# A change to a kernel

A Trainium2 kernel in raw Bass. Each change is traced through the code before it is run; then its result is given, and at the end why.

## The inputs

From the reference program:

~~~python
kernel_name = 'mk_decoder_postln_d1_seqx_r8_62f7e4'
~~~

The reference program's inputs, by name, type and shape:

~~~text
x: float32 [32, 128, 128]
ctx_1024: float32 [32, 128, 128]
mask_BxS2_ik1: int32 [32, 128]
L0_attn_ln1_g: float32 [128]
L0_attn_ln1_b: float32 [128]
L0_attn_ln2_g: float32 [128]
L0_attn_ln2_b: float32 [128]
L0_attn_ln3_g: float32 [128]
L0_attn_ln3_b: float32 [128]
L0_attn_w_pot: float32 [128, 2]
L0_attn_b_pot: float32 [2]
L0_attn_w_bk: float32 [2, 128]
L0_attn_b_bk: float32 [128]
L0_attn_w_qkv: float32 [128, 1536]
L0_attn_b_qkv: float32 [1536]
L0_attn_w_out: float32 [512, 128]
L0_attn_b_out: float32 [128]
L0_attn_w_ff1: float32 [128, 512]
L0_attn_b_ff1: float32 [512]
L0_attn_w_ff2: float32 [512, 128]
L0_attn_b_ff2: float32 [128]
L0_xattn_Wq: float32 [128, 128]
L0_xattn_bq: float32 [128]
L0_xattn_Wk: float32 [128, 128]
L0_xattn_bk: float32 [128]
L0_xattn_Wv: float32 [128, 128]
L0_xattn_bv: float32 [128]
L0_xattn_Wo: float32 [128, 128]
L0_xattn_bo: float32 [128]
L0_ffn_Wr: float32 [8, 128]
L0_ffn_W1: float32 [8, 512, 128]
L0_ffn_b1: float32 [8, 512]
L0_ffn_W2: float32 [8, 128, 512]
L0_ffn_b2: float32 [8, 128]
~~~

## The kernel

This version passes the check below. Parts that the changes do not touch are left out, as marked.

~~~python
from contextlib import ExitStack
import numpy as np
import concourse.bass as bass
from concourse import mybir
F32 = mybir.dt.float32
BF16 = mybir.dt.bfloat16
U32 = mybir.dt.uint32
F32R = mybir.dt.float32r
I32 = mybir.dt.int32
ALU = mybir.AluOpType
ACT = mybir.ActivationFunctionType
AX = mybir.AxisListType
P = 128
SEQS = 32
T = 4
G = SEQS // T
# ... lines 17 to 24 left out
TOPK = 2
TILES = SEQS * TOPK + EXP - 1
# ... lines 27 to 30 left out
PADS = EXP + TILES - SEQS * TOPK
REGION = (SEQS + TILES - SEQS * TOPK + 1) * P
# ... lines 33 to 54 left out
NB = 8
# ... lines 56 to 60 left out
BANK_FIRST.update((name, BANK[name]) for name in ("kf", "cv", "xh3T"))
# ... lines 62 to 68 left out
def bass_decoder(nc, A):
    ctx = ExitStack()
    with ctx:
        def sb(name, shape, dt=F32):
            return ctx.enter_context(nc.sbuf_tensor(name, shape, dt))
        def sem(name):
            return ctx.enter_context(nc.semaphore(name))
        bank = [ctx.enter_context(nc.psum_tensor(f"bank{n}", [P, 512], F32)) for n in range(NB)]
        x_all = sb("x_all", [P, SEQS + 2 * T, P])
        ident = sb("ident", [P, P])
        antid = sb("antid", [P, P])
        tri = sb("tri", [P, P])
        after = sb("after", [P, P])
# ... lines 82 to 124 left out
        xb_rows = [sb(f"xb_rows{k}", [P, T, RW]) for k in range(TOPK)]
        home_all = sb("home_all", [P, SEQS, TOPK], U32)
# ... lines 127 to 161 left out
        S = sb("S", [2 * SEQS, CN + 1, 4])
# ... lines 163 to 190 left out
        stats, mv, vare, rstd = (
            [sb(f"{name}_{n}", [P, T] + dims) for n in range(4)]
            for name, dims in (("stats", [6]), ("mv", [2]), ("vare", []), ("rstd", [])))
# ... lines 194 to 206 left out
        cT = [sb(f"cT{n}", [P, XC, P]) for n in range(2)]
        rsum = sb("rsum", [P, T, XH])
        cx = sb("cx", [P, T, XH, XD])
        cxT = sb("cxT", [P, GT])
        xb = xb_rows[0][:, :, 0:P]
        top8 = sb("top8", [P, T, 8])
        lg = sb("lg", [P, T, EXP])
        top_i = sb("top_i", [P, T, 8], U32)
        top_f = sb("top_f", [P, T, TOPK])
        onehot = sb("onehot", [P, T, TOPK, EXP], BF16)
        chosen = sb("chosen", [P, T, EXP], BF16)
        below = sb("below", [P, T])
        ratio = sb("ratio", [P, T])
        wsum, wrec = sb("wsum", [P, T]), sb("wrec", [P, T])
        places = sb("places", [P, T, EXP])
        picked = sb("picked", [P, T, TOPK, EXP])
        slot_f = sb("slot_f", [P, T, TOPK])
        slot_u = sb("slot_u", [P, T, TOPK], U32)
        rows_sb = v_sb[:, :, :].rearrange("p t n -> p (t n)")[:, 0:ROWS * RW].rearrange("p (r n) -> p r n", n=RW)
        xt = [rows_sb[:, n, 0:P] for n in range(ROWS)]
        tag = [rows_sb[:, n, P:RW] for n in range(ROWS)]
        xtT = [xnT[:, n * P:(n + 1) * P] for n in range(2)]
        w1c = [qT[:, :, :].rearrange("p a n -> p (a n)")[:, n * (FF + FC):(n + 1) * (FF + FC)]
               for n in range(2)]
        hx = [hT[:, :, n * P:(n + 1) * P] for n in range(2)]
        ysb = [xa[:, n, :] for n in range(UNROLL)]
        begun, begun_w = (kT[0:1, n, 0:(EXP - 1) * TILES].rearrange("p (e j) -> p e j", e=EXP - 1)
                          for n in range(2))
# ... lines 235 to 240 stand in the diff
            for name, dims in (("mvc", [2]), ("varec", []), ("rstdc", []), ("shiftc", [])))
        own = [xab[:, n, :] for n in range(UNROLL)]
        rest_ctx, ctx = ctx, ctx.enter_context(ExitStack())
        qr, kr = sb("qr", [P, XC, GT], F32R), sb("kr", [P, XC, GT], F32R)
        ctx.close()
        ctx = rest_ctx
        w2_t = sb("w2_t", [P, EXP, FC, P])
        full = [sem(f"bank{n}_full") for n in range(NB)]
        free = [sem(f"bank{n}_drained") for n in range(NB)]
        pre_loaded = sem("pre_loaded")
        pot_loaded = sem("pot_loaded")
        xT_loaded = [sem(f"xT_loaded{q}") for q in range(4)]
        ones_ready = sem("ones_ready")
        experts_loaded = sem("experts_loaded")
        x_loaded = [sem(f"x_loaded{q}") for q in range(4)]
        weights_loaded = sem("weights_loaded")
        ctx_loaded = sem("ctx_loaded")
        mask_loaded, maskb_ready = sem("mask_loaded"), sem("maskb_ready")
        pool_const = sem("pool_const")
        wpotg_ready, wpotc_ready = sem("wpotg_ready"), sem("wpotc_ready")
        wmean_mm, potbias_mm, potbias_ready = sem("wmean_mm"), sem("potbias_mm"), sem("potbias_ready")
        lnb_ready, cols_ready = sem("lnb_ready"), sem("cols_ready")
        bn1_ready, mv1_ready, vare1_ready, rstd1_ready = (
            sem("bn1_ready"), sem("mv1_ready"), sem("vare1_ready"), sem("rstd1_ready"))
        zpos_mm, zlink = sem("zpos_mm"), sem("zlink")
        z_ready, zln_ready, gamma_ready = sem("z_ready"), sem("zln_ready"), sem("gamma_ready")
        abs_done, exp_done = sem("abs_done"), sem("exp_done")
        drow_mm, scan_link, frac_ready, den_mm, green_ready = (
            sem("drow_mm"), sem("scan_link"), sem("frac_ready"), sem("den_mm"), sem("green_ready"))
        folded = sem("folded")
        bias_mm, bias_ready = sem("bias_mm"), sem("bias_ready")
        xbk_ready = sem("xbk_ready")
        x1_part = sem("x1_part")
        cumg_ready = sem("cumg_ready")
        sum_ready, bn_ready, mv_ready, vare_ready, rstd_ready, xn_ready = (
            [sem(f"{name}{n}") for n in range(4)]
            for name in ("sum_ready", "bn_ready", "mv_ready", "vare_ready", "rstd_ready", "xn_ready"))
        w2_loaded = sem("w2_loaded")
        rows_issued, rows_landed = sem("rows_issued"), sem("rows_landed")
        x1b_ready, xf_ready, xsum_ready, xab_ready = (
            sem("x1b_ready"), sem("xf_ready"), sem("xsum_ready"), sem("xab_ready"))
        high_ready = sem("high_ready")
        rsum_ready = sem("rsum_ready")
        below_ready, ratio_ready, route_link = sem("below_ready"), sem("ratio_ready"), sem("route_link")
        places_ready = sem("places_ready")
        chosen_ready, slot_ready = sem("chosen_ready"), sem("slot_ready")
        xb_copied = sem("xb_copied")
        scattered, xb_free = sem("scattered"), sem("xb_free")
        table_link, table_ready = sem("table_link"), sem("table_ready")
        padded, ends_ready = sem("padded"), sem("ends_ready")
        x_in = [sem(f"x_in{n}") for n in range(ROWS)]
        y_out = [sem(f"y_out{n}") for n in range(UNROLL)]
        turned, turned_copied = sem("turned"), sem("turned_copied")
        w1_in, h_mm, gelu_done, y_mm, y_added = (
            sem("w1_in"), sem("h_mm"), sem("gelu_done"), sem("y_mm"), sem("y_added"))
# ... lines 296 to 301 stand in the diff
            sem("rstdc_ready"), sem("outc_ready"))
        stored = [sem(f"stored{n}") for n in range(2)]
        dve_held, pool_held, sp_held = sem("dve_held"), sem("pool_held"), sem("sp_held")
        own_ready, y_drained = sem("own_ready"), sem("y_drained")
        LN3, LN2, LNA, LNB = range(4)
        xs = nc.dram_tensor("expert_in", (EXP * REGION + GT * TOPK, RW), F32, kind="Internal").ap()
        ys = nc.dram_tensor("expert_out", (SEQS * P * TOPK + PADS * P, P), F32, kind="Internal").ap()
        def nth(g, name):
            b = bank_of(g, name)
            if g is None:
                return NTH_FIRST[name]
            return g * PER_GROUP[b] + (FIRST[b] + (NTH_LAST if isinstance(g, int) else NTH)[name])
        def take(pe, g, name):
            b = bank_of(g, name)
            pe.wait_ge(free[b], nth(g, name) + 1)
            return bank[b]
        def filled(eng, g, name):
            b = bank_of(g, name)
            eng.wait_ge(full[b], nth(g, name) + 1)
            return bank[b]
        def drained(eng, g, name):
            eng.wait_ge(free[bank_of(g, name)], nth(g, name) + 2)
        def settled(eng, g, name):
            b = BANK[name]
            assert PER_GROUP[b] - NTH[name] == FIRST[b] - NTH_FIRST[name]
            eng.wait_ge(free[b], g * PER_GROUP[b] + (NTH_FIRST[name] + 2))
        def pad(eng, experts):
            for e in experts:
                n_pad = 1 if e < EXP - 1 else TILES - SEQS * TOPK + 1
# ... lines 331 to 336 stand in the diff
        POT_LOADS = [
            (w_pot[:, :], A["w_pot"]), (ln1_g[:, :], A["ln1_g"]), (ln1_b[:, :], A["ln1_b"]),
            (b_pot[:, :], A["b_pot"]),
        ]
        PRE_LOADS = [
            (ident[:, :], A["ident"]), (antid[:, :], A["antid"]), (fold_id[:, :], A["fold_id"]),
            (b_bk_bc[:, :], A["b_bk"].broadcast_to([P, P])), (tri[:, :], A["tri"]),
        ]
        LOADS = [
            (after[:, :], A["after"]), (future[:, :], A["future"]),
            (pos_only[:, :], A["pos_only"]),
            (ln2_g[:, :], A["ln2_g"]), (ln2_b[:, :], A["ln2_b"]),
            (ln3_g[:, :], A["ln3_g"]), (ln3_b[:, :], A["ln3_b"]),
            (w_bk_bc[:, 0, :], A["w_bk"][0:1, :].broadcast_to([P, P])),
            (w_bk_bc[:, 1, :], A["w_bk"][1:2, :].broadcast_to([P, P])),
            (w_qkv[:, :], A["w_qkv"]), (b_qk[:, :], A["b_qk"]), (b_v_row[:, :], A["b_v"]),
            (w_out[:, :, :], A["w_out"]), (b_out_bc[:, :], A["b_out"].broadcast_to([P, P])),
            (w_ff1[:, :], A["w_ff1"]), (b_ff1[:, :], A["b_ff1"]), (w_ff2[:, :, :], A["w_ff2"]),
            (b_ff2_bc[:, :], A["b_ff2"].broadcast_to([P, P])),
            (wq_t[:, :], A["wq_t"]), (wk_t[:, :], A["wk_t"]),
            (bq_col[:, :], A["bq"]), (bk_col[:, :], A["bk"]),
            (q_ones[:, :], A["q_ones"]), (k_ones[:, :], A["k_ones"]),
            (place[:, :, :], A["place"]),
            (wv_t[:, :], A["wv_t"]), (wo_t[:, :], A["wo_t"]), (bv_col[:, :], A["bv"]),
            (bo_row[:, :], A["bo"]), (wr_t[:, :], A["wr_t"]),
            (iota_e[:, :], A["iota_e"].broadcast_to([P, EXP])), (iota_t[:, :], A["iota_t"]),
            (home_all[:, :, :], A["home"]),
            (slot_u[:, :, :], A["no_slot"]),
# ... lines 365 to 371 left out
        def _(sp):
            for q in range(4):
                part = slice(q * 2 * GT, (q + 1) * 2 * GT)
                sp.dma_start(x_all[:, 8 * q:8 * q + 8, :],
                             A["x"][:, 8 * q:8 * q + 8, :]).then_inc(x_loaded[q], 16)
                sp.dma_start(xT_all[:, part], A["xT"][:, part]).then_inc(xT_loaded[q], 16)
            for dst, src in PRE_LOADS:
                sp.dma_start(dst, src).then_inc(pre_loaded, 16)
            for dst, src in LOADS:
                sp.dma_start(dst, src).then_inc(weights_loaded, 16)
            def load_mask(at):
                sp.dma_start(mask_i[0:P:32, :], A["mask"][:, bass.ds(at, GT)].broadcast_to([4, GT])
                             ).then_inc(mask_loaded, 16)
            sp.wait_ge(green_ready, 1)
            def load_context(at):
                sp.dma_start(ctxT[:, :], A["ctxT"][:, bass.ds(at, GT)]).then_inc(ctx_loaded, 16)
                load_mask(at)
            load_context(0)
            with sp.Fori(0, G - 1) as g:
                filled(sp, g, f"ks{XC - 1}")
                load_context(g * GT + GT)
                sp.wait_ge(scattered, g * (16 * T * TOPK) + 16 * T * TOPK)
                sp.sem_inc(xb_free, 1)
            sp.wait_ge(scattered, 16 * SEQS * TOPK)
            sp.sem_inc(xb_free, 1)
            filled(sp, G - 1, "st3i3")
            drained(sp, G - 1, "mT3")
            sp.dma_start(w2_t[:, :, :, :], A["w2_t"]).then_inc(w2_loaded, 16)
            def row_of(j):
                return sp.value_load(tab[0:1, 1, j:j + 1], min_val=0, max_val=EXP * REGION - P)
            def row_in(j, row):
                if j == 0:
                    sp.wait_ge(padded, 16 * EXP)
                    sp.wait_ge(scattered, 16 * (SEQS + T) * TOPK)
                    sp.sem_inc(rows_landed, 1)
                if j >= ROWS:
                    sp.wait_ge(y_out[j % UNROLL], 16 * ((j - ROWS) // UNROLL + 1))
                    sp.sem_inc(sp_held, 1)
                sp.dma_start(rows_sb[:, j % ROWS, :], xs[bass.ds(row, P), :]).then_inc(x_in[j % ROWS], 16)
            sp.wait_ge(ends_ready, 1)
            pad(sp, range(0, EXP, 2))
            sp.wait_ge(table_ready, 1)
            early = [row_of(j) for j in range(4)]
            for j in range(TILES):
                row_in(j, early[j] if j < 4 else row_of(j))
            for n in range(UNROLL):
                sp.wait_ge(y_out[n], 16 * len(range(n, TILES, UNROLL)))
            both = ys[0:SEQS * P * TOPK, :].rearrange("(p s k) n -> p s (k n)", p=P, k=TOPK)
            def rows_back(g, first, last):
                return sp.dma_start(two_rows[g][:, first:last, :, :].rearrange("p t k n -> p t (k n)"),
# ... lines 422 to 428 stand in the diff
                sp.sem_inc(sp_held, 1)
                if g + 1 == G:
                    sp.wait_ge(rest_out, 1)
                sp.dma_start(A["out"][:, g * T:g * T + T, :], acc[g][:, :, :]).then_inc(stored[g % 2], 16)
            for n in range(2):
                sp.wait_ge(stored[n], 16 * (G // 2))
        @block.scalar
        def _(act):
            for dst, src in POT_LOADS:
                act.dma_start(dst, src).then_inc(pot_loaded, 16)
            act.wait_ge(z_ready, 1)
            nc.scalar.activation(zabs[:, :], zpot[:, 1, :], ACT.Abs).then_inc(abs_done, 1)
            act.wait_ge(abs_done, 1)
            nc.scalar.activation(zln[:, :], zabs[:, :], ACT.Exp, scale=-1.0).then_inc(exp_done, 1)
            act.wait_ge(exp_done, 1)
            nc.scalar.activation(zabs[:, :], zln[:, :], ACT.Ln, bias=1.0).then_inc(zln_ready, 1)
            act.wait_ge(weights_loaded, 16 * len(LOADS))
            act.wait_ge(ones_ready, 2)
            nc.scalar.activation(lnb_cols[:, 1, :], ones[:, :], ACT.Copy, scale=ln2_b[:, 0:1]).then_inc(cols_ready, 1)
            nc.scalar.activation(lnb_cols[:, 2, :], ones[:, :], ACT.Copy, scale=bv_col[:, 0:1]).then_inc(cols_ready, 1)
            for dst, src in EXPERT_LOADS:
                act.dma_start(dst, src).then_inc(experts_loaded, 16)
            nc.scalar.activation(w_out[:, :, :], w_out[:, :, :], ACT.Copy, scale=ETA).then_inc(folded, 1)
            nc.scalar.activation(wq_t[:, :], wq_t[:, :], ACT.Copy, scale=XSCALE).then_inc(folded, 1)
            nc.scalar.activation(place_r[:, :, :], place[:, :, :], ACT.Copy).then_inc(folded, 1)
            nc.scalar.activation(ident_b[:, :], ident[:, :], ACT.Copy).then_inc(folded, 1)
            nc.scalar.activation(future_b[:, :], future[:, :], ACT.Copy).then_inc(folded, 1)
            nc.scalar.activation(pos_only_b[:, :], pos_only[:, :], ACT.Copy).then_inc(folded, 1)
            nc.scalar.activation(tri_b[:, :], tri[:, :], ACT.Copy).then_inc(folded, 1)
# ... lines 458 to 467 left out
            def queries(g, p):
                drain(g, f"q{p}", qT[:, p, :], ACT.Identity, bias=bg_qk[:, p:p + 1])
            def high_part(g, name, bias):
                b = filled(act, g, name)
                nc.scalar.activation(high[:, :], b[:, :], ACT.Identity, bias=bias).then_inc(high_ready, 1)
# ... lines 473 to 476 left out
            def keys(g, p):
                drain(g, f"k{p}", kT[:, p, :], ACT.Identity, bias=bg_qk[:, PAIRS + p:PAIRS + p + 1])
            def heb_copy(g, t):
                drain(g, f"hpv{t}", hebT[t % 2][:, :, :].rearrange("p a n -> p (a n)"))
            def placed_keys(g, c):
                b = filled(act, g, f"ks{c}")
                nc.scalar.activation(kr[:, c, :], b[:, :], ACT.Identity, bias=k_ones[:, c:c + 1]
                                     ).then_inc(free[bank_of(g, f"ks{c}")], 1)
            def placed_queries(g, c):
                b = filled(act, g, f"qs{c}")
                nc.scalar.activation(qr[:, c, :], b[:, :], ACT.Identity, bias=q_ones[:, c:c + 1]
# ... lines 488 to 548 left out
                act.wait_ge(xn_ready[LNB], ln_nth(g, T - 1) + 1)
                nc.scalar.activation(xb_rows[1][:, :, 0:P], xb[:, :, :], ACT.Copy).then_inc(xb_copied, 1)
                act.wait_ge(below_ready, g + 1)
                nc.scalar.activation(ratio[:, :], below[:, :], ACT.Exp).then_inc(ratio_ready, 1)
                if not last:
                    drain(g, "xh3T", xnT[:, :])
                    keys_high(g)
                    context_values(g)
            with act.Fori(0, G - 1) as g:
                group(g)
            group(G - 1, True)
            act.wait_ge(ends_ready, 1)
            pad(act, range(EXP - 1, 0, -2))
            act.sem_inc(gelu_done, 2)
            def gelu(j):
                act.wait_ge(h_mm, j + 1 + 2)
                act.wait_ge(y_mm, j + 1)
                for c in range(FC):
                    ins = nc.scalar.activation(hx[j % 2][:, c, :], bank[2 + j % 2][:, c * P:(c + 1) * P], ACT.Gelu,
                                               bias=w1c[j % 2][:, FF + c:FF + c + 1])
                ins.then_inc(gelu_done, 1)
            def own_rows(j):
                act.wait_ge(x_in[j % ROWS], 16 * (j // ROWS + 1))
                nc.scalar.activation(own[j % UNROLL], xt[j % ROWS], ACT.Copy,
                                     scale=tag[j % ROWS][:, OWN - P:OWN - P + 1]).then_inc(own_ready, 1)
            act.sem_inc(own_ready, UNROLL)
            for j in range(TILES):
                gelu(j)
                own_rows(j)
# ... lines 578 to 584 stand in the diff
                last_norm(g)
        @block.gpsimd
        def _(pool):
            nc.gpsimd.memset(ones[:, :], 1.0).then_inc(ones_ready, 1)
            nc.gpsimd.memset(mean_w[:, :], 1.0 / P).then_inc(ones_ready, 1)
            nc.gpsimd.memset(minus_half[:, :], -0.5).then_inc(pool_const, 1)
            nc.gpsimd.memset(Y[:, 0:2, :, :, :], 0.0).then_inc(pool_const, 1)
            nc.gpsimd.memset(S[:, 0, :], 0.0).then_inc(pool_const, 1)
            nc.gpsimd.memset(vpad[:, :, :, :], 0.0).then_inc(pool_const, 1)
            nc.gpsimd.memset(ones_b[:, :], 1.0).then_inc(pool_const, 1)
            for k in range(TOPK):
                nc.gpsimd.memset(xb_rows[k][:, :, :], 0.0).then_inc(pool_const, 1)
            for n in range(2):
                nc.gpsimd.memset(negmax[n][:, :, :], 0.0).then_inc(pool_const, 1)
            nc.gpsimd.memset(mask_i[:, :], 0).then_inc(pool_const, 1)
            pool.wait_ge(pool_const, 10)
            nc.gpsimd.memset(Y[:, 0, 0, 0, :], 1.0).then_inc(pool_const, 1)
            nc.gpsimd.memset(Y[:, 1, 1, 0, :], 1.0).then_inc(pool_const, 1)
            nc.gpsimd.memset(S[:, 0, 2:3], 1.0).then_inc(pool_const, 1)
            nc.gpsimd.memset(vpad[:, :, :, XD:XD + 1], 1.0).then_inc(pool_const, 1)
            nc.gpsimd.memset(xb_rows[0][:, :, OWN:OWN + 1], 1.0).then_inc(pool_const, 1)
            for q in range(4):
                part = slice(8 * q, 8 * q + 8)
                pool.wait_ge(mv1_ready, q + 1)
                nc.gpsimd.tensor_scalar(rstd1[:, part], mv1[:, part, 1], EPS, None, ALU.add).then_inc(vare1_ready, 1)
                pool.wait_ge(vare1_ready, q + 1)
                nc.gpsimd.tensor_tensor(rstd1[:, part], rstd1[:, part], minus_half[:, part], ALU.pow
                                        ).then_inc(rstd1_ready, 1)
            nc.gpsimd.memset(x_all[:, SEQS:, :], 0.0).then_inc(folded, 1)
            def ln_scale(stage, k, t, n=1):
                last = ln_nth(k, t + n)
                pool.wait_ge(mv_ready[stage], last)
                pool.sem_inc(pool_held, 1)
# ... lines 618 to 630 left out
            def masks(k):
                pool.wait_ge(mask_loaded, k * 16 + 16)
                pool.sem_inc(pool_held, 1)
                nc.gpsimd.tensor_copy(mask_b[:, :], mask_i[:, :]).then_inc(maskb_ready, 1)
            def heb_residual(k, first=False):
                pool.wait_ge(sum_ready[LN2], ln_nth(k, T))
                if not first:
                    pool.wait_ge(sum_ready[LN3], ln_nth(k, 0))
                pool.sem_inc(pool_held, 1)
# ... lines 640 to 646 left out
            def group_sum(k):
                pool.wait_ge(xf_ready, k + 1)
                pool.wait_ge(sum_ready[LN3], ln_nth(k, T))
                pool.sem_inc(pool_held, 1)
                nc.gpsimd.tensor_tensor(xsum[:, :, :], xf[:, :, :], xheb[:, :, :], ALU.add
                                        ).then_inc(xsum_ready, 1)
            def row_out(t):
                for k in range(TOPK):
# ... lines 655 to 657 left out
            def rows_out():
                for t in range(T):
                    row_out(t)
                    pool.sem_inc(rows_issued, 1)
# ... lines 662 to 681 left out
            def group(g, last=False):
# ... lines 683 to 717 left out
                pool.sem_inc(pool_held, 1)
            with pool.Fori(0, G - 1) as g:
                group(g)
            group(G - 1, True)
            rows_out()
            def results_out(j):
                pool.wait_ge(y_added, j + 1 + 2)
                pool.sem_inc(pool_held, 1)
# ... lines 726 to 730 left out
            def last_scale(g):
                pool.wait_ge(mvc_ready, g * T + T)
                pool.sem_inc(pool_held, 1)
# ... lines 734 to 738 left out
            for g in range(G):
                last_scale(g)
        @block.vector
        def _(dve):
            nc.vector.memset(gamma[:, SEQS:], 0.0).then_inc(scan_link, 1)
            nc.vector.memset(green[:, :, SEQS:], 0.0).then_inc(scan_link, 1)
            def first_stats(q):
                dve.wait_ge(x_loaded[q], 16)
                for n in range(8 * q, 8 * q + 8):
                    nc.vector.bn_stats(st1[:, n, :], x_all[:, n, :]).then_inc(bn1_ready, 1)
# ... lines 749 to 762 left out
            nc.vector.tensor_tensor(w_potc[:, :], w_potg[:, :], bank[2][:, 0:2], ALU.subtract
# ... lines 764 to 767 left out
            nc.vector.tensor_copy(pot_bias[:, :], bank[3][:, 0:2]).then_inc(potbias_ready, 1)
# ... lines 769 to 775 left out
            nc.vector.tensor_tensor(
                zpot[:, :, :], bank[4][:, 0:2 * SEQS].rearrange("p (s a) -> p a s", a=2),
# ... lines 778 to 803 left out
            link(nc.vector.tensor_copy(d_row[:, :, :].rearrange("p a n -> p (a n)"), bank[5][0:rows, 0:2 * P]))
# ... lines 805 to 864 left out
            nc.vector.tensor_scalar(neg_id[:, :], ident[0:SEQS, 0:SEQS], -1.0, None, ALU.mult
# ... lines 866 to 869 left out
            nc.vector.tensor_tensor(bg_qk[:, :], bank[7][:, 0:2 * PAIRS], b_qk[:, :], ALU.add
                                    ).then_inc(bias_ready, 1)
            dve.wait_ge(bias_mm, 2)
            nc.vector.tensor_copy(bg_v[:, :], bank[2][:, :]).then_inc(bias_ready, 1)
            dve.wait_ge(bias_mm, 3)
            nc.vector.tensor_tensor(bg_ff1[:, :], bank[3][:, 0:FC], b_ff1[:, :], ALU.add).then_inc(bias_ready, 1)
            dve.wait_ge(bias_mm, 4)
            nc.vector.tensor_copy(bo_bc[:, :], bank[4][:, 0:P]).then_inc(bias_ready, 1)
            dve.wait_ge(den_mm, 1)
            link(nc.vector.tensor_copy(den[:, :, :].rearrange("p a s -> p (a s)"), bank[6][:, 0:2 * SEQS]))
# ... lines 880 to 886 left out
            def ln_stats(stage, k, t, src):
                dve.wait_ge(sum_ready[stage], ln_nth(k, t) + 1)
                nc.vector.bn_stats(stats[stage][:, t, :], src).then_inc(bn_ready[stage], 1)
            def ln_moments(stage, k, t):
                dve.wait_ge(bn_ready[stage], ln_nth(k, t) + 1)
                dve.sem_inc(dve_held, 1)
                nc.vector.bn_aggr(mv[stage][:, t, :], stats[stage][:, t, :]).then_inc(mv_ready[stage], 1)
# ... lines 894 to 947 left out
            def heb_sum(g, k, t):
# ... lines 949 to 954 left out
                dve.sem_inc(sum_ready[LN3], 1)
# ... lines 956 to 978 left out
            def group(g, last=False):
# ... lines 980 to 982 left out
                def residual_stats(stage, name, t, src):
                    drained(dve, g, name)
                    dve.sem_inc(sum_ready[stage], 1)
# ... lines 986 to 1072 left out
                for k in range(TOPK):
# ... lines 1074 to 1086 left out
                dve.sem_inc(dve_held, 1)
# ... lines 1088 to 1091 left out
                dve.sem_inc(dve_held, 1)
# ... lines 1093 to 1100 left out
                nc.vector.tensor_copy(top_f[:, :, :], top_i[:, :, 0:TOPK]).then_inc(route_link, 1)
                dve.wait_ge(route_link, g * 6 + 3)
                nc.vector.tensor_tensor(
                    onehot[:, :, :, :].rearrange("p t k e -> p (t k) e"),
                    iota_e[:, :].unsqueeze(1).broadcast_to([P, T * TOPK, EXP]),
                    top_f[:, :, :].rearrange("p t k -> p (t k)").unsqueeze(2).broadcast_to(
                        [P, T * TOPK, EXP]), ALU.is_equal).then_inc(route_link, 1)
# ... lines 1108 to 1126 left out
                for k in range(TOPK):
                    ins = nc.vector.tensor_tensor(picked[:, :, k, :], onehot[:, :, k, :], places[:, :, :],
# ... lines 1129 to 1138 left out
            with dve.Fori(0, G - 1) as g:
                group(g)
            group(G - 1, True)
# ... lines 1142 to 1146 left out
            drained(dve, G - 1, "rank")
# ... lines 1148 to 1172 left out
            dve.sem_inc(turned_copied, 2)
            dve.sem_inc(y_added, 2)
            dve.sem_inc(y_drained, 2)
            def turned_rows(j):
                dve.wait_ge(turned, j + 1 + UNROLL)
                dve.wait_ge(h_mm, j + 1)
                nc.vector.tensor_copy(xtT[j % 2], bank[j % 2][:, 0:P]).then_inc(turned_copied, 1)
# ... lines 1180 to 1185 left out
            def results(j, e):
# ... lines 1187 to 1189 left out
                nc.vector.tensor_tensor(ysb[j % UNROLL], bank[4 + j % 2][:, 0:P],
                                        b2_bc[:, bass.ds(e, 1), :].rearrange("p a n -> p (a n)"), ALU.add
                                        ).then_inc(y_drained, 1)
            def weighed(j):
                dve.wait_ge(own_ready, j + 1 + UNROLL)
                dve.wait_ge(y_drained, j + 1 + 2)
                nc.vector.scalar_tensor_tensor(
                    out=ysb[j % UNROLL], in0=ysb[j % UNROLL], scalar=tag[j % ROWS][:, GATE - P:GATE - P + 1],
                    in1=own[j % UNROLL], op0=ALU.mult, op1=ALU.add).then_inc(y_added, 1)
            dve.wait_ge(table_ready, 1)
            dve.wait_ge(experts_loaded, 16 * len(EXPERT_LOADS))
            experts = [expert_of(0), expert_of(1), expert_of(2)]
            weights(0, experts[0])
            weights(1, experts[1])
            turned_rows(0)
            turned_rows(1)
            for j in range(TILES):
                if j + 2 < TILES:
                    turned_rows(j + 2)
                    weights(j + 2, experts[j + 2])
                if j > 0:
                    weighed(j - 1)
                if j + 3 < TILES:
                    experts.append(expert_of(j + 3))
                results(j, experts[j])
            weighed(TILES - 1)
            def combine(g):
                if g == 0:
                    dve.wait_ge(y_back_part, 16)
# ... lines 1219 to 1231 stand in the diff
                    nc.vector.bn_aggr(mvc[g][:, t, :], stats[0][:, t, :]).then_inc(mvc_ready, 1)
            def shift(g):
                dve.wait_ge(rstdc_ready, g + 1)
                nc.vector.scalar_tensor_tensor(out=shiftc[g][:, :], in0=mvc[g][:, :, 0], scalar=-1.0,
                                               in1=rstdc[g][:, :], op0=ALU.mult, op1=ALU.mult
                                               ).then_inc(shiftc_ready, 1)
            for g in range(G):
                combine(g)
                if g:
                    shift(g - 1)
            shift(G - 1)
            for t in range(T // 2, T):
                ins = nc.vector.tensor_scalar(acc[G - 1][:, t, :], acc[G - 1][:, t, :],
                                              mvc[G - 1][:, t, 0:1], rstdc[G - 1][:, t:t + 1],
                                              ALU.subtract, ALU.mult)
            ins.then_inc(rest_out, 1)
        @block.tensor
        def _(pe):
            mm = nc.tensor.matmul
            def fill(n, b=7):
                for _ in range(n):
                    mm(bank[b][:, 0:P], mean_w[:, :], ones[:, :], start=True, stop=True)
            def potentials(q):
                fill(1)
                pe.wait_ge(xT_loaded[q], 16)
                for n in range(8 * q, 8 * q + 8):
                    ins = mm(bank[4][:, 2 * n:2 * n + 2], xT_all[:, n * P:(n + 1) * P], w_potc[:, :],
                             start=True, stop=True)
                ins.then_inc(zpos_mm, 1)
            pe.wait_ge(ones_ready, 2)
            fill(25)
            pe.wait_ge(pot_loaded, 16 * len(POT_LOADS))
            pe.wait_ge(ones_ready, 2)
            pe.wait_ge(wpotg_ready, 1)
            mm(bank[2][:, 0:2], mean_w[:, :], w_potg[:, :], start=True, stop=True).then_inc(wmean_mm, 1)
            pe.wait_ge(lnb_ready, 1)
            mm(bank[3][:, 0:2], lnb_cols[:, 0, :], w_pot[:, :], start=True, stop=False)
            mm(bank[3][:, 0:2], ones[0:1, :], b_pot[:, :], start=False, stop=True).then_inc(potbias_mm, 1)
            pe.wait_ge(wpotc_ready, 1)
            for q in range(4):
                potentials(q)
            pe.wait_ge(pre_loaded, 16 * len(PRE_LOADS))
            pe.wait_ge(zlink, 4)
            for part in range(2):
                for way, perm in enumerate((ident, antid)):
                    last = mm(bank[5][SEQS * way:SEQS * way + SEQS, P * part:P * part + P],
# ... lines 1278 to 1280 left out
            for j in range(2 * PAIRS):
                last = mm(bank[7][:, j:j + 1], w_qkv[:, j * P:(j + 1) * P], ln2_b[:, :], start=True, stop=True)
            last.then_inc(bias_mm, 1)
            pe.wait_ge(cols_ready, 2)
            mm(bank[2][:, :], lnb_cols[:, 1, :], w_qkv[:, 2 * FF:3 * FF], start=True, stop=False)
            mm(bank[2][:, :], ones[0:1, :], b_v_row[:, :], start=False, stop=True).then_inc(bias_mm, 1)
            for j in range(FC):
                last = mm(bank[3][:, j:j + 1], w_ff1[:, j * P:(j + 1) * P], ln3_b[:, :], start=True, stop=True)
            last.then_inc(bias_mm, 1)
            mm(bank[4][:, 0:P], lnb_cols[:, 2, :], wo_t[:, :], start=True, stop=False)
            mm(bank[4][:, 0:P], ones[0:1, :], bo_row[:, :], start=False, stop=True).then_inc(bias_mm, 1)
# ... lines 1292 to 1297 left out
            for part in range(2):
                o = bank[6][:, SEQS * part:SEQS * part + SEQS]
                mm(o, frac[0:2 * SEQS, part, :], fold_id[:, :], start=True, stop=False)
                last = mm(o, d_row[0:SEQS, part, :], neg_id[:, :], start=False, stop=True)
# ... lines 1302 to 1304 left out
            for b in range(NB):
                pe.sem_inc(free[b], 1)
            def done(g, ins, name):
# ... lines 1308 to 1310 left out
            def spin(b, n, first=0):
                for _ in range(n):
                    mm(b[:, tile(first).start:], ident_b[:, :],
                       future_b[:, :].unsqueeze(1).broadcast_to([P, T - first, P]), start=True, stop=True)
            def turn(g, name, stage, k, src, spins=(0, 0, 0, 0), b=None):
                b = b or take(pe, g, name)
                for t in range(T):
                    spin(b, spins[t], t)
                    pe.wait_ge(xn_ready[stage], ln_nth(k, t) + 1)
                    ins = nc.tensor.transpose(b[:, tile(t)], src[:, t, :], ident[:, :])
                done(g, ins, name)
            def wide(g, name, lhsT, rhs):
                b = take(pe, g, name)
                done(g, mm(b[:, :], lhsT, rhs, start=True, stop=True), name)
            def decays(g, k):
                pe.wait_ge(cumg_ready, k + 1)
                b = take(pe, g, "decay")
                mm(b[:, :], after[:, :], cumg[:, :, :].rearrange("p t n -> p (t n)"), start=True, stop=True)
                for t in range(T):
                    ins = mm(b[:, tile(t)], ident_b[:, :], future_b[:, :], start=False,
                             stop=True, skip_group_check=True)
                done(g, ins, "decay")
# ... lines 1333 to 1345 left out
            def scores(g, t):
# ... lines 1347 to 1349 left out
                for p in range(PAIRS):
                    for r in range(2):
                        rows = slice(HD * r, HD * r + HD)
                        ins = mm(halves[r][:, tile(p)], kT[rows, p, tile(t)], qT[rows, p, tile(t)],
                                 start=True, stop=True)
                        if p == PAIRS - 1:
                            done(g, ins, f"at{t}r{r}")
# ... lines 1357 to 1359 left out
            def context_values(g):
                b = take(pe, g, "cv")
                for t in range(T):
                    ins = mm(b[:, tile(t)], ctxT[:, tile(t)], wv_t[:, :], start=True, stop=True)
                done(g, ins, "cv")
            def place_keys(g):
# ... lines 1366 to 1368 left out
                for part, rows in enumerate((high, low)):
                    for c in range(XC):
                        r = slice(32 * c, 32 * c + 32)
                        mm(b[c][:, :], place_r[r, 2 + part, :], rows[r, :], start=(part == 0), stop=False)
                for c in range(XC):
                    r = slice(32 * c, 32 * c + 1)
                    done(g, mm(b[c][:, :], pos_only_b[r, :], mask_b[r, :], start=False, stop=True), f"ks{c}")
            def place_queries(g):
                drained(pe, g, "qf")
                b = [take(pe, g, f"qs{c}") for c in range(XC)]
                for part, rows in enumerate((high, low)):
                    for c in range(XC):
                        r = slice(32 * c, 32 * c + 32)
                        ins = mm(b[c][:, :], place_r[r, part, :], rows[r, :], start=(part == 0), stop=(part == 1))
                        if part == 1:
                            done(g, ins, f"qs{c}")
            def weigh(g, t):
# ... lines 1386 to 1389 left out
                for p in range(PAIRS):
                    for r in range(2):
                        h = 2 * p + r
                        ins = mm(b[HD * r:HD * r + HD, tile(p)], v_sb[:, t, h * HD:(h + 1) * HD],
                                 at[t % 2][:, r, p, :], start=True, stop=True)
                done(g, ins, f"hpv{t}")
            def heb_out(g, t):
                drained(pe, g, f"hpv{t}")
                b = take(pe, g, f"wo{t}")
                for p in range(PAIRS):
                    ins = mm(b[:, 0:P], hebT[t % 2][:, p, :], w_out[:, p, :], start=(p == 0),
                             stop=(p == PAIRS - 1))
                done(g, ins, f"wo{t}")
# ... lines 1403 to 1405 left out
            spin(b, 6)
            pe.wait_ge(sum_ready[LN2], 1)
            spin(b, 6)
            pe.wait_ge(sum_ready[LN2], T)
            spin(b, 6)
# ... lines 1411 to 1431 left out
            def group(g, last=False):
                def max_scores(t):
# ... lines 1434 to 1436 left out
                    for c in range(XC):
                        for i in range(4):
                            rows = slice(32 * i, 32 * i + 32)
                            ins = mm(b[i][:, tile(c)], qr[rows, c, tile(t)], kr[rows, c, tile(t)],
                                     start=True, stop=True)
                            if c == XC - 1:
                                done(g, ins, f"mx{t}i{i}")
                def turn_max(t):
# ... lines 1445 to 1447 left out
                    done(g, nc.tensor.transpose(b[:, 0:P], negmax[t % 2][:, :, :].rearrange("p i n -> p (i n)"),
                                             ident[:, :]), f"mT{t}")
                def key_scores(t):
                    b = [take(pe, g, f"st{t}i{i}") for i in range(4)]
                    drained(pe, g, f"mT{t}")
                    for c in range(XC):
                        for i in range(4):
                            rows = slice(32 * i, 32 * i + 32)
                            ins = mm(b[i][:, tile(c)], kr[rows, c, tile(t)], qm[t % 2][rows, c, :],
                                     start=True, stop=True)
                            if c == XC - 1:
                                done(g, ins, f"st{t}i{i}")
                def attend(t):
# ... lines 1461 to 1465 left out
                    for c in range(XC):
                        for i in range(4):
                            ins = mm(b[32 * i:32 * i + 32, tile(c)], vpad[:, t, 4 * c + i, :],
                                     pT[t % 2][:, i, c, :], start=True, stop=True)
                    done(g, ins, f"xpv{t}")
                def turn_context(t):
                    drained(pe, g, f"xpv{t}")
                    b = take(pe, g, f"ctT{t}")
                    for c in range(XC):
                        ins = nc.tensor.transpose(b[:, tile(c)], cT[t % 2][:, c, :], ident[:, :])
                    done(g, ins, f"ctT{t}")
# ... lines 1477 to 1482 left out
                for t in range(T):
                    b = take(pe, g, f"ff2t{t}")
                    for c in range(FC):
                        if t == 0:
                            drained(pe, g, f"ff1c{c}")
                        ins = mm(b[:, 0:P], hT[:, c, tile(t)], w_ff2[:, c, :], start=(c == 0),
                                 stop=(c == FC - 1))
                    done(g, ins, f"ff2t{t}")
# ... lines 1491 to 1547 left out
                for t in range(T):
                    drained(pe, g, f"ctT{t}")
                    ins = nc.tensor.transpose(b[:, tile(t)], cx[:, t, :, :].rearrange("p h d -> p (h d)"),
                                              ident[:, :])
                done(g, ins, "cxT")
# ... lines 1553 to 1555 left out
                for t in range(T):
                    b = take(pe, g, f"xo{t}")
                    done(g, mm(b[:, 0:P], cxT[:, tile(t)], wo_t[:, :], start=True, stop=True), f"xo{t}")
# ... lines 1559 to 1568 left out
                for t in range(T):
                    ins = mm(b[:, t * EXP:(t + 1) * EXP], xnT[:, tile(t)], wr_t[:, :], start=True, stop=True)
                done(g, ins, "rl")
# ... lines 1572 to 1577 left out
                mm(b[:, 0:T * EXP], tri_b[:, :], chosen[:, :, :].rearrange("p t e -> p (t e)"), start=True,
                   stop=True)
                for t in range(T - 1):
                    later = T - 1 - t
                    mm(b[:, (t + 1) * EXP:T * EXP], ones_b[:, :],
                       chosen[:, t, :].unsqueeze(1).broadcast_to([P, later, EXP]), start=False, stop=True,
                       skip_group_check=True)
                for t in range(T):
                    ins = mm(b[:, T * EXP:T * EXP + EXP], ones_b[:, :], chosen[:, t, :], start=(t == 0),
                             stop=(t == T - 1))
                done(g, ins, "rank")
            with pe.Fori(0, G - 1) as g:
                group(g)
            group(G - 1, True)
            for b in range(NB):
                pe.wait_ge(free[b], (G - 1) * PER_GROUP[b] + FIRST[b] + LAST[b] + 1)
            spin(bank[7], 6)
            for n in range(T):
                pe.wait_ge(rows_issued, n + 1)
                spin(bank[7], 11)
            pe.wait_ge(rows_landed, 1)
            spin(bank[7], 6)
# ... lines 1600 to 1602 left out
            pe.sem_inc(turned, UNROLL)
            pe.sem_inc(h_mm, 2)
            pe.sem_inc(y_mm, 2)
            def turn_rows(j):
                pe.wait_ge(x_in[j % ROWS], 16 * (j // ROWS + 1))
                nc.tensor.transpose(bank[j % 2][:, 0:P], xt[j % ROWS], ident[:, :]).then_inc(turned, 1)
            def hidden(j):
                pe.wait_ge(w1_in, j + 1)
                for c in range(FC):
                    ins = mm(bank[2 + j % 2][:, c * P:(c + 1) * P], w1c[j % 2][:, c * P:(c + 1) * P],
                             xtT[j % 2], start=True, stop=True)
                ins.then_inc(h_mm, 1)
            def outputs(j):
                e = pe.value_load(tab[0:1, 0, j:j + 1], min_val=0, max_val=EXP - 1)
                if j + 1 == TILES:
                    pe.wait_ge(y_drained, j + 1)
                pe.wait_ge(gelu_done, j + 1 + 2)
                for c in range(FC):
                    ins = mm(bank[4 + j % 2][:, 0:P], hx[j % 2][:, c, :],
                             w2_t[:, bass.ds(e, 1), c, :].rearrange("p a n -> p (a n)"), start=(c == 0),
                             stop=(c == FC - 1))
                ins.then_inc(y_mm, 1)
            turn_rows(0)
            turn_rows(1)
            pe.wait_ge(turned_copied, 2 + 1)
            hidden(0)
            pe.wait_ge(turned_copied, 2 + 2)
            for j in range(TILES):
                if j + 2 < TILES:
                    turn_rows(j + 2)
# ... lines 1633 to 1638 stand in the diff
    c = np.ascontiguousarray
    head, d = np.divmod(np.arange(32), XD)
    place = np.zeros((XC, 32, 4, 4, 32), np.float32)
    for which, copies in enumerate(((0, 1), (2,), (0, 2), (1,))):
        for n in copies:
            place[:, np.arange(32), which, head, n * XD + d] = 1.0
    row_one = np.zeros((4, 32, XC), np.float32)
    row_one[:, 24, :] = 1.0
    k_one = np.zeros((4, 32, XC), np.float32)
    for n in range(XC):
        k_one[:, 28 + n, n] = 1.0
    pos = np.zeros((P, 4, 32), np.float32)
    pos[:, :, 24] = MASKED
    b = f["L0_attn_b_qkv"]
    return {
        "x": c(f["x"].transpose(1, 0, 2)), "xT": c(f["x"].reshape(SEQS * P, P).T),
        "ctxT": c(f["ctx_1024"].reshape(SEQS * P, P).T), "mask": c(f["mask_BxS2_ik1"].reshape(1, -1)),
        "w_pot": f["L0_attn_w_pot"], "b_pot": f["L0_attn_b_pot"].reshape(1, 2),
        "ln1_g": f["L0_attn_ln1_g"].reshape(P, 1), "ln1_b": f["L0_attn_ln1_b"].reshape(P, 1),
        "ln2_g": f["L0_attn_ln2_g"].reshape(P, 1), "ln2_b": f["L0_attn_ln2_b"].reshape(P, 1),
        "ln3_g": f["L0_attn_ln3_g"].reshape(P, 1), "ln3_b": f["L0_attn_ln3_b"].reshape(P, 1),
        "ident": np.eye(P, dtype=np.float32), "antid": c(np.eye(P, dtype=np.float32)[::-1]),
        "tri": (i128[:, None] <= i128[None, :]).astype(np.float32),
        "after": (i128[:, None] > i128[None, :]).astype(np.float32),
        "future": (i128[None, :] < i128[:, None]).astype(np.float32) * np.float32(FAR),
        "pos_only": pos.reshape(P, P), "place": place.reshape(P, 4, P),
        "fold_id": c(np.tile(np.eye(SEQS, dtype=np.float32), (2, 1))),
        "w_bk": f["L0_attn_w_bk"], "b_bk": f["L0_attn_b_bk"].reshape(1, P),
# ... lines 1667 to 1684 left out
        "home": c(np.arange(SEQS * P * TOPK, dtype=np.uint32).reshape(P, SEQS, TOPK)),
        "no_slot": c(np.arange(P * T * TOPK, dtype=np.uint32).reshape(P, T, TOPK) + EXP * REGION),
        "spare": c(np.pad((np.arange(PADS * P, dtype=np.uint32) + SEQS * P * TOPK)[:, None],
# ... lines 1688 to 1702 left out
~~~

## The check

Each version is built for the chip and then run in the instruction-level simulator with its race detector on. The run must end, and the outputs must be finite and agree with the reference within bounds. A version can fail by a data race, a semaphore race, a deadlock, NaN or inf, wrong values, a read of memory that it has not written, or a refusal by the build. The simulator fills memory that was never written with NaN and refuses most reads of bytes that still belong to an earlier tile.

## Change 1, to the kernel above

~~~diff
--- before.py
+++ after.py
@@ -235,6 +235,7 @@
         two_rows = [mix[:, m // 2, m % 2 * 2 * GT:(m % 2 + 1) * 2 * GT].rearrange(
             "p (t k n) -> p t k n", t=T, k=TOPK) for m in range(4)] + [
             x_all[:, m * T * TOPK:(m + 1) * T * TOPK, :].rearrange("p (t k) n -> p t k n", k=TOPK) for m in range(4)]
+        SUMS = {2: 6, 4: 7, 5: 0, 6: 1}
         acc = [x1, x1b, xbk, cumg, x2, xheb, xn, decay]
         mvc, varec, rstdc, shiftc = (
             [sb(f"{name}{m}", [P, T] + dims) for m in range(G)]
@@ -296,6 +297,7 @@
         combined = sem("combined")
         y_back = [sem(f"y_back{n}") for n in range(G)]
         y_back_part = sem("y_back_part")
+        y_summed = sem("y_summed")
         shiftc_ready, rest_out = sem("shiftc_ready"), sem("rest_out")
         bnc_ready, mvc_ready, varc_ready, rstdc_ready, outc_ready = (
             sem("bnc_ready"), sem("mvc_ready"), sem("varc_ready"),
@@ -331,6 +333,8 @@
                 end = eng.value_load(ends_i[0:1, e:e + 1], min_val=e * REGION, max_val=e * REGION + SEQS * P)
                 rows = xs[bass.ds(end, n_pad * P), :]
                 eng.dma_start(rows.bitcast(U32), A["spare"][e * P:(e + n_pad) * P, :]).then_inc(padded, 16)
+        def summed(g, t):
+            return bank[SUMS[g]][:, t * P:(t + 1) * P] if g in SUMS else acc[g][:, t, :]
         def ln_nth(k, t):
             return k * T + t
         block = ctx.enter_context(nc.Block())
@@ -422,7 +426,10 @@
                                     both[:, g * T + first:g * T + last, :])
             rows_back(0, 0, 2).then_inc(y_back_part, 16)
             rows_back(0, 2, T).then_inc(y_back[0], 16)
+            AFTER = {2: y_back_part, 3: y_back[0], 4: y_back[1], 6: y_back[2], 7: y_back[3]}
             for g in range(1, G):
+                if g in AFTER:
+                    sp.wait_ge(AFTER[g], 16)
                 rows_back(g, 0, T).then_inc(y_back[g], 16)
             for g in range(G):
                 sp.wait_ge(outc_ready, g + 1)
@@ -578,7 +585,7 @@
             def last_norm(g):
                 act.wait_ge(shiftc_ready, g + 1)
                 for t in range(T if g + 1 < G else T // 2):
-                    ins = nc.scalar.activation(acc[g][:, t, :], acc[g][:, t, :], ACT.Identity,
+                    ins = nc.scalar.activation(acc[g][:, t, :], summed(g, t), ACT.Identity,
                                                scale=rstdc[g][:, t:t + 1], bias=shiftc[g][:, t:t + 1])
                 ins.then_inc(outc_ready, 1)
             for g in range(G):
@@ -1219,13 +1226,19 @@
                     nc.vector.tensor_tensor(acc[g][:, 0:2, :], two_rows[g][:, 0:2, 0, :], two_rows[g][:, 0:2, 1, :],
                                             ALU.add).then_inc(combined, 1)
                 first = 2 if g == 0 else 0
-                dve.wait_ge(y_back[g], 16)
-                nc.vector.tensor_tensor(acc[g][:, first:T, :], two_rows[g][:, first:T, 0, :],
-                                        two_rows[g][:, first:T, 1, :], ALU.add).then_inc(combined, 1)
+                if g in SUMS:
+                    dve.wait_ge(y_summed, list(SUMS).index(g) + 1)
+                    dve.sem_inc(dve_held, 1)
+                    dve.wait_ge(mvc_ready, g * T)
+                else:
+                    dve.wait_ge(y_back[g], 16)
+                    nc.vector.tensor_tensor(acc[g][:, first:T, :], two_rows[g][:, first:T, 0, :],
+                                            two_rows[g][:, first:T, 1, :], ALU.add).then_inc(combined, 1)
+                done = 2 + len([m for m in range(1, g + 1) if m not in SUMS])
                 for t in range(T):
-                    dve.wait_ge(combined, g + 2 if g or t >= 2 else 1)
+                    dve.wait_ge(combined, done if g or t >= 2 else 1)
                     dve.sem_inc(dve_held, 1)
-                    nc.vector.bn_stats(stats[0][:, t, :], acc[g][:, t, :]).then_inc(bnc_ready, 1)
+                    nc.vector.bn_stats(stats[0][:, t, :], summed(g, t)).then_inc(bnc_ready, 1)
                 for t in range(T):
                     dve.wait_ge(bnc_ready, g * T + t + 1)
                     dve.sem_inc(dve_held, 1)
@@ -1633,6 +1646,18 @@
                 if j + 1 < TILES:
                     hidden(j + 1)
                 outputs(j)
+            def sum_rows(g):
+                pe.wait_ge(y_back[g], 16)
+                for k in range(TOPK):
+                    ins = mm(bank[SUMS[g]][:, :], ident[:, :], two_rows[g][:, :, k, :],
+                             start=(k == 0), stop=(k == TOPK - 1))
+                ins.then_inc(y_summed, 1)
+            pe.wait_ge(y_back_part, 16)
+            spin(bank[5], 5)
+            pe.wait_ge(y_back[1], 16)
+            spin(bank[5], 3)
+            for g in SUMS:
+                sum_rows(g)
 def host_layout(inp):
     f = {k: np.asarray(v) for k, v in inp.items()}
     i128 = np.arange(P)
~~~

### Trace

1. The diff, hunk by hunk.
- `SUMS = {2: 6, 4: 7, 5: 0, 6: 1}`: group to PSUM bank.
- New semaphore `y_summed`.
- `summed(g, t)`: a [128,128] slice of `bank[SUMS[g]]`, else `acc[g][:, t, :]`.
- SP: waits from `AFTER` before `rows_back` for g = 2, 3, 4, 6, 7.
- ACT `last_norm`: input becomes `summed(g, t)`, output stays `acc[g]`.
- DVE `combine`: for g in SUMS the add and the `y_back[g]` wait go; waits on `y_summed` and `mvc_ready` come; the `combined` target becomes `done`; `bn_stats` reads `summed`.
- PE: waits on `y_back_part` and `y_back[1]`, `spin(bank[5], 5)`, `spin(bank[5], 3)`, then `sum_rows` into banks 6, 7, 0, 1.

2. SP waits. Can an `AFTER` wait block for ever? g=2 waits for `y_back_part`, g=3 `y_back[0]`, g=4 `y_back[1]`, g=6 `y_back[2]`, g=7 `y_back[3]`. Each is a DMA that SP issued earlier, with one increment of 16 on its own semaphore. All are reachable and unambiguous.

3. `combined` counts. Increments: two at g=0, one each at g=1, 3, 7, five in all. `done`: g=0 gives 2 (1 for t<2); g=1: 3; g=2: 3; g=3: 4; g=4, 5, 6: 4; g=7: 5. Apart from the 1 for t<2 at g=0, each target equals the number of adds issued up to then.

4. `y_summed`. PE runs g = 2, 4, 5, 6 and increments on the k=1 matmul each time; DVE waits for 1, 2, 3, 4 through `list(SUMS).index(g) + 1`. The Trainium skill, "TensorE: Matmul & The Clock Gate", states that matmuls start and finish in program order, so the increment on k=1 covers k=0. The dropped `dve.wait_ge(y_back[g], 16)` moves to `pe.wait_ge(y_back[g], 16)`; for these groups only PE reads `two_rows[g]`.

5. `stats[0]` reuse. Does `bn_stats` of group g overwrite `stats[0][:, t, :]` while `bn_aggr` of group g-1 still reads it? For g in SUMS, `dve.wait_ge(mvc_ready, g * T)` waits for 8, 16, 20, 24; the aggregates of groups up to g-1 give exactly 4g. That line closes it. For g=3 and 7 the chain of add and `combined` wait is as before the change.

6. Operands of `sum_rows`. `ident` is F32 [128,128]; the moving operand `two_rows[g][:, :, k, :]` is [128, 4, 128], 512 columns, one bank. For g=4 to 6 it lies in `x_all` (F32); for g=2 in `mix`, whose declaration is left out. `start=True` at k=0 clears the bits of the whole bank and k=1 accumulates: identity times row 0 plus identity times row 1 equals the removed add. `bn_stats` and the activation each take one PSUM tensor input, which VectorE and ScalarE may read.

7. Banks 6, 7, 0, 1: earlier users. Banks 0 and 1 were read by `turned_rows`. Banks 6 and 7 were drained under the `free[b]` waits and bank 7 then written by spins. Every `sum_rows` follows `y_back[g]`, which SP issues after all `y_out` waits, which follow `y_added` from `weighed(TILES - 1)`. That instruction waits for `y_drained` at `TILES + 2`, raised by the last `results`, which in turn depends on the last `outputs`, `hidden` and `turned_rows`. The old reads are complete.

8. DVE against ACT in one bank. `last_norm(2)` waits for `shiftc_ready` 3, from `shift(2)`, behind `rstdc_ready` 3, behind the pool's `mvc_ready` 12, behind `bnc_ready` 12: all four `bn_stats` on bank 6 are complete. DVE later reads banks 7, 0, 1, never 6 again; the same chain holds per group. `acc[g]` for SUMS groups is now written first by ACT, all four t since g+1 < G, and stored after `outc_ready`. The split group 7 is not in SUMS, so the `rest_out` path still reads a summed `acc[7]`.

9. The spins on bank 5. `spin` with first=0 writes `b[:, tile(0).start:]`, all 512 columns, `start=True, stop=True`, and carries no increment. Earlier readers: `results(j)` reads `bank[4 + j % 2][:, 0:P]`. `pe.wait_ge(y_back_part, 16)` lies behind the chain of step 7, so every such read has finished before the first spin. A spin against `outputs(j)` is matmul against matmul on the full array, in order. Nothing printed reads bank 5 afterwards.

10. Does spinning read anything stale? `ident_b` and `future_b` were written by ACT with `folded` increments and are used by earlier spins; nothing printed rewrites them.

11. Bank 7 write by `sum_rows(4)` against `spin(bank[7], 6)` before the expert loop: same engine, program order, and many waited `y_mm` increments lie between. Spins on bank 5 overlap DVE reads of bank 6 only in time; banks differ. PE writing bank 7, 0 or 1 while DVE or ACT reads bank 6: again different banks. The Trainium skill, "PSUM — Partial Sum Buffer", gives the collision per bank and quadrant, so these pairs do not collide.

12. `acc` aliasing. With the add gone, ACT writes `acc[2]` (`xbk`), `acc[4]` (`x2`), `acc[5]` (`xheb`), `acc[6]` (`xn`) without a preceding DVE write. Their earlier readers belong to the group phase, which precedes the expert loop and `shiftc_ready`. The declarations of these tiles are left out.

13. Deadlock across engines. PE needs `y_back[2]`, `[4]`, `[5]`, `[6]`; SP issues all `rows_back` before waiting for `outc_ready`, depending on DMAs only. DVE at g=2 needs `y_summed` 1, which needs `y_back_part`, `y_back[1]` and `y_back[2]`. No wait points back from SP or PE to DVE in this stage, so the graph has no cycle. The final PE instruction, the k=1 matmul of g=6, is waited for by DVE at `y_summed` 4.

14. Neighbours on DVE. At g in SUMS three waits now stand before `bn_stats(t=0)`: `y_summed`, `mvc_ready`, `combined`, with `dve.sem_inc(dve_held, 1)` after the first and third. All are standalone waits whose targets are met by steps 3 to 5. At g=3, `shift(1)` precedes the add and touches only `shiftc`, `mvc`, `rstdc`. The `stats[0]` writes at g=3 follow `combined` 4, the completion of an add queued in order behind `bn_aggr` of group 2, the same arrangement per group as before.

15. Weighing. No count disagrees, no wait is unreachable, and every new PSUM read has a writer under the same bank name. The riskiest new access is the PE write to banks 0 and 1 and the spin into bank 5 after DVE's expert-stage reads, closed by `pe.wait_ge(y_back_part, 16)`; next is the `stats[0]` overwrite, closed by `dve.wait_ge(mvc_ready, g * T)`. The dtype of `mix` stays unseen. The forecast is a pass.

Verdict before the run: it passes the check (chance of passing: 77 in 100).

### Result

The version passed the check. It also gave the right result on a Trainium2 chip.

## Why change 1 passed

A near version failed with a data race:

~~~text
PsumBankConflict: PSUM bank conflict (core 0): Activation READ(bank1) and the earlier DVE READ(bank1) both use PSUM bank 1, partitions 0-31, and nothing orders them: the earlier instruction is DVE instruction #1697 and engine Activation is only synchronized with DVE instructions through #1695.
[cut]
~~~

From that version to this one:

~~~diff
--- before.py
+++ after.py
@@ -236,5 +236,5 @@
             "p (t k n) -> p t k n", t=T, k=TOPK) for m in range(4)] + [
             x_all[:, m * T * TOPK:(m + 1) * T * TOPK, :].rearrange("p (t k) n -> p t k n", k=TOPK) for m in range(4)]
-        SUMS = {2: 6, 4: 7, 6: 0, 7: 1}
+        SUMS = {2: 6, 4: 7, 5: 0, 6: 1}
         acc = [x1, x1b, xbk, cumg, x2, xheb, xn, decay]
         mvc, varec, rstdc, shiftc = (
@@ -1255,5 +1255,5 @@
             shift(G - 1)
             for t in range(T // 2, T):
-                ins = nc.vector.tensor_scalar(acc[G - 1][:, t, :], summed(G - 1, t),
+                ins = nc.vector.tensor_scalar(acc[G - 1][:, t, :], acc[G - 1][:, t, :],
                                               mvc[G - 1][:, t, 0:1], rstdc[G - 1][:, t:t + 1],
                                               ALU.subtract, ALU.mult)
~~~

The easiest place to break was the sharing of a PSUM bank between VectorE (`bn_stats` on `summed(g, t)`) and ScalarE (`last_norm`). The rule comes from the Trainium skill, "PSUM — Partial Sum Buffer": two engines on one bank and quadrant at once collide, read against read and at disjoint columns included. The message agrees with it.

For g = 2, 4, 5, 6 the line `act.wait_ge(shiftc_ready, g + 1)` stands behind `rstdc_ready`, `mvc_ready` and `bnc_ready`, so all four `bn_stats` of that bank are complete before ScalarE reads it, and VectorE does not return to the bank.

Group 7 is normalised by two engines at once: ScalarE takes t = 0, 1 after `shiftc_ready` reaches 8, while VectorE runs `tensor_scalar` on t = 2, 3 right after `shift(G - 1)`, with no wait between the two. With `SUMS = {2: 6, 4: 7, 6: 0, 7: 1}` both read `bank[1]`. The message names Activation and DVE reads of bank 1, DVE #1697 against a synchronisation through #1695; likely #1695 is `shift(G - 1)` and #1697 the second `tensor_scalar`.

`SUMS = {2: 6, 4: 7, 5: 0, 6: 1}` leaves 7 out, so both engines work on disjoint `t` slices of `acc[7]` in SBUF. The near version on a chip: not run.

The trace in hindsight. Step 8 decided it: it followed the wait chain per bank and noted that the split group 7 is outside `SUMS`, though it gave the summed `acc[7]` as the reason and did not name the two-engine bank read that this avoids. Two sentences of the trace are false, without effect on the verdict. Step 11 has the spins on bank 5 overlap VectorE's reads of bank 6 in time, but the spins stand before `sum_rows(2)` in TensorE's order and those reads wait for `y_summed`, so the spins have finished. Step 13 says that no wait points back from SP to DVE, but `sp.wait_ge(rest_out, 1)` does; there is no cycle because that wait stands after every `rows_back`. Step 15 ranked banks 0, 1, 5 and `stats[0]` as riskiest; the near version broke at group 7. Steps 6, 7, 8, 10 and 12 rested on left-out lines: the dtype of `mix`, the increments in `results_out` and `last_scale`, other writers of `future_b`, the `acc` declarations. Steps 5 and 14 rested the g = 3, 7 reuse of `stats[0]` on the earlier arrangement. The pass settles these doubts.

To carry over. When a change moves a tile from SBUF into a PSUM bank, list every engine that reads it, above all where VectorE and ScalarE split the tile by columns: slices that are independent in SBUF need a wait between the engines once they share a bank and quadrant.
